# A change to a kernel

A Trainium2 kernel in Tile for eight cores. Each change is traced through the code before it is run; then its result is given, and at the end why.

## The inputs

From the reference program:

~~~python
kernel_name = 'mk_decoder_preln_d1_seqx_r4_a5c9f9'
~~~

The reference program's inputs, by name, type and shape, before any split over the cores:

~~~text
x: bfloat16 [16, 256, 256]
ctx_1024: bfloat16 [16, 256, 256]
L0_attn_w_qkv: bfloat16 [256, 768]
L0_attn_w_out: bfloat16 [256, 256]
L0_attn_b_out: bfloat16 [256]
L0_xattn_ln_media_w: bfloat16 [256]
L0_xattn_ln_media_b: bfloat16 [256]
L0_xattn_ln_lat_w: bfloat16 [256]
L0_xattn_ln_lat_b: bfloat16 [256]
L0_xattn_Wq: bfloat16 [256, 512]
L0_xattn_Wk: bfloat16 [256, 512]
L0_xattn_Wv: bfloat16 [256, 512]
L0_xattn_Wout: bfloat16 [512, 256]
L0_ffn_Wm: bfloat16 [256, 256]
L0_ffn_bm: bfloat16 [256]
L0_ffn_expert_emb: bfloat16 [32, 16]
L0_ffn_W1: bfloat16 [16, 32, 128]
L0_ffn_b1: bfloat16 [16, 128]
L0_ffn_W2: bfloat16 [16, 128, 32]
L0_ffn_b2: bfloat16 [16, 32]
L0_ffn_Wo: bfloat16 [256, 256]
L0_ffn_bo: bfloat16 [256]
~~~

## The kernel

This version passes the check below. Parts that the changes do not touch are left out, as marked.

~~~python
import contextlib
import itertools
import numpy as np
from concourse import bass, mybir
from concourse.kernels.custom_comms.operand import DstId, remote_transfer
from concourse.libnrt import (
    TRN2_NUM_CORES_PER_NODE as NODE,
    PhysicalAddress,
    get_dma_mask_from_physical,
    logical_to_physical_core_id,
)
BF = mybir.dt.bfloat16
F32 = mybir.dt.float32
ALU = mybir.AluOpType
ACTF = mybir.ActivationFunctionType
AX = mybir.AxisListType
EPS = 1e-5
RMAX = 1.0e18
RMIN = 1.0e-18
BIG = 1.0e9
def input_shard_spec():
    sh = (("core_a", "core_b", "hbm"), None, None)
    return {"x": sh, "ctx_1024": sh}
def _const_arrays():
    eye = np.ascontiguousarray((np.eye(128, dtype=np.float32).view(np.uint32) >> 16).astype(np.uint16))
    theta = (1.0 / 10000.0 ** (np.arange(0, 16, 2, dtype=np.float32) / np.float32(16))).astype(np.float32)
    ang = np.outer(np.concatenate([np.arange(j, 256, 2) for j in range(2)]).astype(np.float32), theta)
    d = np.arange(128) % 16
    cf = np.zeros((128, 88), np.float32)
    cf[:, 0:64] = eye.view(np.float32)
    cf[:, 64:80] = -1e-6 * np.arange(16)
    for h in range(8):
        cf[:, 80 + h] = np.arange(128) // 16 == h
    rt = np.zeros((128, 2, 256), np.float32)
    rt[:, 0] = np.cos(ang).T[d % 8]
    rt[:, 1] = np.sin(ang).T[d % 8] * np.where(d < 8, -1.0, 1.0)[:, None]
    ct = np.zeros((128, 256), np.float32)
    for hp in range(4):
        for e in range(16):
            a = e // 6
            ct[32 * hp + e, 32 * a:32 * a + 32] = 1.0
            ct[32 * hp + e, 96 + e] = 1.0
    sel = np.zeros((128, 4, 128), np.float32)
    for hp in range(4):
        sel[32 * hp:32 * hp + 32, hp] = ct[32 * hp:32 * hp + 32, 0:128]
    sel = np.ascontiguousarray((sel.reshape(128, 512).view(np.uint32) >> 16).astype(np.uint16))
    sa = np.zeros((128, 268), np.float32)
    sa[:, 0:256] = sel.view(np.float32)
    for e in range(16):
        for b in range(6):
            sa[96 + e, 256 + b] = 1.0 if e % 6 == b else 0.0
            sa[96 + e, 262 + b] = 0.0 if e % 6 == b else -BIG
    return cf, rt, sa
def kernel(tc, ins, outs):
    nc = tc.nc
# ... lines 56 to 59 left out
    with contextlib.ExitStack() as es:
        pool = lambda n, b, **k: es.enter_context(tc.tile_pool(name=n, bufs=b, **k))
        cp = pool("const", 1)
        wp = pool("work", 2)
# ... lines 64 to 66 left out
        def ps(g, shape, dt=F32):
            t = mmp.tile([128, 512], F32, name=f"mm{g}", tag=f"mm{g}")
            ap = t[:]
            if dt == BF:
                ap = ap.bitcast(BF)
            n = int(np.prod(shape[1:]))
            ap = ap[:, 0:n]
            if len(shape) == 3:
                ap = ap.rearrange("p (a b) -> p a b", a=shape[1])
            elif len(shape) == 4:
                ap = ap.rearrange("p (a b c) -> p a b c", a=shape[1], b=shape[2])
            return ap
        HM = 12
        def ring(pat, **k):
            return wp.tile([128, 1024], BF, name="hm", tag="hm", bufs=HM)[:].rearrange(pat, **k)
        def bg():
            return big.tile([128, 2, 512], F32, name="bgt", tag="bgt")
        def mm(out, l, r, start=True, stop=True):
            nc.tensor.matmul(out, l, r, start=start, stop=stop)
        def wload(name, src, shape, q=None):
            t = cp.tile(shape, BF, name=name)
            (q or nc.sync).dma_start(out=t[:], in_=src)
            return t
        cf = cp.tile([128, 88], F32, name="cf")
        rt = cp.tile([128, 2, 256], F32, name="rt")
        x_sb = [wload("x0", ins["x"][0].rearrange("(p j) d -> p j d", j=2), [128, 2, 256])]
        nc.scalar.dma_start(out=cf[:], in_=cf_d[:])
        wqkv = cp.tile([128, 2, 768], BF, name="wqkv")
# ... lines 95 to 99 left out
        ident = cf[:, 0:64].bitcast(BF)
        nhalf = cp.tile([128, 2], F32, name="nhalf")
        nc.gpsimd.memset(nhalf[:], -0.5)
        warm = cp.tile([128, 2], F32, name="warm")
        nc.scalar.activation(warm[:], nhalf[:], ACTF.Exp)
        zero = cp.tile([128, 512], BF, name="zero")
        nc.vector.memset(zero[:].bitcast(F32), 0.0)
        vec = cp.tile([128, 128], BF, name="vec")
        nc.gpsimd.memset(vec[:].bitcast(F32), 0.0)
        wout = wload("wout", ins["L0_attn_w_out"].rearrange("(c p) n -> p c n", p=128), [128, 2, 256], nc.scalar)
        bout = wload("bout", ins["L0_attn_b_out"][:].unsqueeze(0), [1, 256], nc.scalar)
        for i, n in enumerate(["L0_xattn_ln_media_w", "L0_xattn_ln_media_b", "L0_xattn_ln_lat_w", "L0_xattn_ln_lat_b", "L0_ffn_bm"]):
            nc.sync.dma_start(out=vec[2 * i:2 * i + 2, :], in_=ins[n].rearrange("(c p) -> c p", p=128))
        nc.sync.dma_start(out=vec[10:26, :], in_=ins["L0_ffn_b1"][:, :])
        wk = wload("wk", ins["L0_xattn_Wk"].rearrange("(c p) n -> p c n", p=128), [128, 2, 512])
        wv = wload("wv", ins["L0_xattn_Wv"].rearrange("(c p) n -> p c n", p=128), [128, 2, 512])
        wq = wload("wq", ins["L0_xattn_Wq"].rearrange("(c p) n -> p c n", p=128), [128, 2, 512])
        wo2 = wload("wo2", ins["L0_xattn_Wout"].rearrange("(c p) n -> p c n", p=128), [128, 4, 256])
        wm = wload("wm", ins["L0_ffn_Wm"].rearrange("(c p) n -> p c n", p=128), [128, 2, 256])
        sa = cp.tile([128, 268], F32, name="sa")
        selA = sa[:, 0:256].bitcast(BF).rearrange("p (h m) -> p h m", h=4)
        w1 = cp.tile([128, 2, 16, 128], BF, name="w1")
        w1m = cp.tile([128, 6, 128], BF, name="w1m")
        w2 = cp.tile([128, 6, 3, 32], BF, name="w2")
        b1r = cp.tile([128, 128], BF, name="b1r")
        embD = cp.tile([128, 64], BF, name="embD")
        b2bd = cp.tile([128, 128], BF, name="b2bd")
        def load_ffn():
            for t in (embD[:], b2bd[:], w1m[:].rearrange("p b i -> p (b i)")):
                nc.gpsimd.memset(t.bitcast(F32), 0.0)
            nc.gpsimd.memset(w2[:, 4:6, 2, :], 0.0)
            for a in range(4):
                nc.sync.dma_start(out=embD[32 * a:32 * a + 32, 16 * a:16 * a + 16], in_=ins["L0_ffn_expert_emb"][:, :])
            for a in range(2):
                nc.sync.dma_start(out=w1[32 * a:32 * a + 32, a], in_=ins["L0_ffn_W1"].rearrange("e d i -> d e i"))
            for a in range(3):
                n = min(6, 16 - 6 * a)
                nc.sync.dma_start(out=w2[:, 0:n, a, :], in_=ins["L0_ffn_W2"][6 * a:6 * a + n].rearrange("b i o -> i b o"))
            nc.sync.dma_start(out=sa[:], in_=sa_d[:])
            nc.sync.dma_start(out=b1r[96:112], in_=ins["L0_ffn_b1"][:, :])
            for a in range(3):
                n = min(6, 16 - 6 * a)
                nc.sync.dma_start(out=w1m[32 * a:32 * a + 32, 0:n], in_=ins["L0_ffn_W1"][6 * a:6 * a + n].rearrange("b d i -> d b i"))
            for a in range(4):
                nc.sync.dma_start(out=b2bd[32 * a + 16:32 * a + 32, 32 * a:32 * a + 32], in_=ins["L0_ffn_b2"][:, :])
        wo = cp.tile([128, 2, 256], BF, name="wo")
        bo = cp.tile([1, 256], BF, name="bo")
        va_ = [cp.tile([128, 2, 16, 17], BF, name=f"va{b}") for b in range(2)]
        xv_ = [cp.tile([128, 4, 8, 65], BF, name=f"xv{b}") for b in range(2)]
        RC = cp.tile([128, 2, 2, 24], F32, name="RC")
        ones = cp.tile([128, 1], BF, name="ones")
        ones_r = cp.tile([1, 128], BF, name="ones_r")
        vecT = cp.tile([128, 26], F32, name="vecT")
        b2T = cp.tile([128, 128], BF, name="b2T")
        b2wo = cp.tile([128, 2, 256], BF, name="b2wo")
        wr = ring("p (c n) -> p c n", c=2)
        for i in range(2):
            nc.scalar.copy(wr.rearrange("p c (h y d) -> p c h y d", y=2, d=8)[:, :, :, i, :], wqkv[:, :, 0:512].rearrange("p c (h y d) -> p c h y d", y=2, d=8)[:, :, :, 1 - i, :])
        def setup_x():
            pv = ps(0, [128, 128], BF)
            nc.tensor.transpose(pv, vec[:], ident)
            nc.vector.tensor_copy(vecT[:], pv[:, 0:26])
        def setup_ffn():
            nc.sync.dma_start(out=wo[:], in_=ins["L0_ffn_Wo"].rearrange("(c p) n -> p c n", p=128))
            nc.sync.dma_start(out=bo[:], in_=ins["L0_ffn_bo"][:].unsqueeze(0))
            for b in range(6):
                nc.gpsimd.tensor_scalar(w1m[96:112, b, :], b1r[96:112], sa[96:112, 256 + b:257 + b], sa[96:112, 262 + b:263 + b], op0=ALU.mult, op1=ALU.add)
            pb = ps(1, [128, 128], BF)
            nc.tensor.transpose(pb, b2bd[:], ident)
            nc.vector.tensor_copy(b2T[:], pb)
            pw = ps(1, [128, 2, 256])
            for c in range(2):
                mm(pw[:, c], b2T[:], wo[:, c, :])
            nc.vector.tensor_copy(b2wo[:], pw)
        def set_ones():
            for v in va_:
                nc.gpsimd.memset(v[:, :, :, 16:17], 1.0)
            for v in xv_:
                nc.gpsimd.memset(v[:, :, :, 64:65], 1.0)
            nc.gpsimd.memset(ones[:], 1.0)
            nc.gpsimd.memset(ones_r[:], 1.0)
        hmask = [ring("p (h t) -> p h t", h=4) for _ in range(2)]
        def set_hmask():
            for h in range(8):
                nc.gpsimd.tensor_copy(hmask[h // 4][:, h % 4], cf[:, 80 + h:81 + h].to_broadcast([128, 256]))
        def warm_up(n):
            t = ps(1, [128, 512])
            for _ in range(n):
                mm(t, zero[:, 0:128], zero[:])
        def stats(src, j, mv):
            st = wp.tile([128, 6], F32, name="st", tag="st", bufs=16)
            nc.vector.bn_stats(st[:], src)
            nc.vector.bn_aggr(mv[:, j, :], st[:])
        def ln_factor(mv, tag, double=False):
            ve = wp.tile([128, 2], F32, name="ve", tag="ve" + tag)
            nc.vector.tensor_scalar(ve[:], mv[:, :, 1], 1.0 + EPS if double else 1.0, EPS * EPS if double else EPS, op0=ALU.mult, op1=ALU.add)
            rs = wp.tile([128, 2], F32, name="rs", tag="rs" + tag)
            nc.gpsimd.tensor_tensor(rs[:], ve[:], nhalf[:, 0:2], op=ALU.pow)
            return mv, rs
        def ln_stats(src, tag, factor=True):
            mv = wp.tile([128, 2, 2], F32, name="mv", tag="mv" + tag)
            for j in range(2):
                stats(src[:, j, :], j, mv)
            return ln_factor(mv, tag) if factor else mv
        def ln_apply(b, src, st):
            mv, rs = st
            xn = wp.tile([128, 2, 256], BF, name="xn", tag="xn", bufs=6)
            for j in range(2):
                nc.vector.tensor_scalar(xn[:, j, :], src[:, j, :], mv[:, j, 0:1], rs[:, j:j + 1], op0=ALU.subtract, op1=ALU.mult)
            pt = ps(b, [128, 2, 256], BF)
            for c in range(2):
                for j in range(2):
                    nc.tensor.transpose(pt[:, c, 128 * j:128 * j + 128], xn[:, j, 128 * c:128 * c + 128], ident)
            return pt
        def run(*gens):
            for g in gens:
                for _ in g:
                    pass
        S = [dict() for _ in range(2)]
        def attn_norm(b):
            pt = ln_apply(b, x_sb[b][:], S[b]["st"])
            xnT = wp.tile([128, 2, 256], BF, name="xnT", tag="xnT")
            nc.scalar.copy(xnT[:], pt)
            S[b].update(xnT=xnT, qk=cp.tile([128, 2, 2, 256], BF, name=f"qk{b}"), qT=cp.tile([128, 2, 8, 256], BF, name=f"qT{b}"))
        def attn_qk(b, c2):
            xnT = S[b]["xnT"]
            if (b, c2) == (0, 0):
# ... lines 227 to 240 left out
        def attn_rope(b, c2):
            qk, qT = S[b]["qk"], S[b]["qT"]
            t1 = wp.tile([128, 2, 256], BF, name="t1", tag="t1")
            t2 = wp.tile([128, 2, 256], BF, name="t2", tag="t2")
# ... lines 245 to 251 left out
        def attn_v(b):
            xnT = S[b]["xnT"]
            pvv = ps(b, [128, 2, 256])
            for j in range(2):
                for c in range(2):
                    mm(pvv[:, j], xnT[:, c, 128 * j:128 * j + 128], wqkv[:, c, 512:768], c == 0, c == 1)
            (nc.scalar.copy if b else nc.vector.tensor_copy)(va_[b][:, :, :, 0:16], pvv.rearrange("p j (h d) -> p j h d", d=16))
        def new_P():
            return wp.tile([128, 8192], BF, name="P", tag="P")
        def attn_scores(b):
            P = S[b]["P"] = new_P()
# ... lines 263 to 273 left out
        def safe_block(b, s_ps, n, scale, dsts):
            nm = wp.tile([128, 1], F32, name="snm", tag="snm")
            nc.vector.tensor_reduce(nm[:], s_ps, axis=AX.X, op=ALU.max, negate=True)
            nc.vector.tensor_scalar(nm[:], nm[:], scale, None, op0=ALU.mult)
            e = wp.tile([128, 512], BF, name="sex", tag="sex", bufs=1)
            nc.scalar.activation(e[:, 0:n], s_ps, ACTF.Exp, bias=nm[:], scale=scale)
            pt = ps(b, [128, n], BF)
            for k in range(n // 128):
                nc.tensor.transpose(pt[:, 128 * k:128 * k + 128], e[:, 128 * k:128 * k + 128], ident)
            nc.vector.tensor_copy(dsts, pt.rearrange("p (k q) -> p k q", q=128))
        def attn_scores_safe(b):
            P = S[b]["P"] = new_P()
            qT, kT = S[b]["qT"], S[b]["qk"]
            Pv = P[:].rearrange("p (k h q) -> p k h q", k=2, h=16)
            for j in range(2):
                for h in range(16):
                    c = h // 8
                    sp = ps(b, [128, 256])
                    mm(sp, qT[:, c, h % 8, 128 * j:128 * j + 128], kT[:, c, 1, :])
                    safe_block(b, sp, 256, 0.25, Pv[:, :, h, 128 * j:128 * j + 128])
        def attn_out(b):
# ... lines 295 to 297 left out
            x1 = s["x1"] = rp.tile([128, 2, 256], F32, name="x1", tag="x1")
            os_, oTs = [], []
            for j in range(2):
# ... lines 301 to 309 left out
                o = wp.tile([128, 16, 16], BF, name="o", tag=f"o{b}")
# ... lines 311 to 313 left out
            for j in range(2):
# ... lines 315 to 317 left out
                oT = wp.tile([128, 2, 128], BF, name="oT", tag=f"oT{b}")
# ... lines 319 to 321 left out
            mv = s["zmv"] = wp.tile([128, 2, 2], F32, name="mv", tag="mvz")
# ... lines 323 to 330 left out
        def x_ctx(b, g):
# ... lines 332 to 347 left out
            nc.scalar.copy(xv[:, 0:2, :, 0:64], t[:].rearrange("p k (h d) -> p k h d", d=64))
        def x_k(b, half, m2, g=None, act=False):
            kv, xk = S[b]["kv"], S[b]["xk"]
            pk = ps(b if g is None else g, [128, 2, 256])
            for mi in range(2):
                m = 2 * m2 + mi
                for c in range(2):
                    mm(pk[:, mi, :], wk[:, c, 128 * m:128 * m + 128], kv[:, c, 256 * half:256 * half + 256], c == 0, c == 1)
            (nc.scalar.copy if act else nc.vector.tensor_copy)(xk[:, 2 * m2:2 * m2 + 2, 256 * half:256 * half + 256], pk)
        def x_v(b, half, g=None, act=False):
            kv, xv = S[b]["kv"], S[b]["xv"]
            for k2 in range(2):
                kt = 2 * half + k2
                pvv = ps(b if g is None else g, [128, 512])
                for c in range(2):
                    mm(pvv, kv[:, c, 128 * kt:128 * kt + 128], wv[:, c, :], c == 0, c == 1)
                (nc.scalar.copy if act else nc.vector.tensor_copy)(xv[:, kt, :, 0:64], pvv.rearrange("p (h d) -> p h d", d=64))
                yield
        def x_norm(b):
            s = S[b]
            st = ln_factor(s["zmv"], "z", True)
            yield
            pt = ln_apply(b, s["x1"][:], st)
            yield
            for c in range(2):
                nc.vector.tensor_scalar(s["kv"][:, c, 256:512], pt[:, c, :], vecT[:, 4 + c:5 + c], vecT[:, 6 + c:7 + c], op0=ALU.mult, op1=ALU.add)
            s["xq"] = ring("p (m t) -> p m t", m=4)
            yield
        def x_q(b, m2):
            kv, xq = S[b]["kv"], S[b]["xq"]
            pk = ps(b, [128, 2, 256])
            for mi in range(2):
                m = 2 * m2 + mi
                for c in range(2):
                    mm(pk[:, mi, :], wq[:, c, 128 * m:128 * m + 128], kv[:, c, 256:512], c == 0, c == 1)
            (nc.vector.tensor_copy if m2 or b else nc.scalar.copy)(xq[:, 2 * m2:2 * m2 + 2, :], pk)
        def x_scores(b, k2, m2):
            s = S[b]
            xk, xq = s["xk"], s["xq"]
            Pv = s["P"][:].rearrange("p (h k q) -> p h k q", h=8, k=4)
            for c in (2 * m2, 2 * m2 + 1):
                t = bg()
                for ki in range(2):
                    kt = 2 * k2 + ki
                    for r in range(2):
                        mm(t[:, r, 256 * ki:256 * ki + 256], xk[64 * r:64 * r + 64, c, 128 * kt:128 * kt + 128], xq[64 * r:64 * r + 64, c, :])
                nc.scalar.activation(Pv[:, 2 * c:2 * c + 2, 2 * k2:2 * k2 + 2, :].rearrange("p r k q -> p r (k q)"), t[:], ACTF.Exp, scale=0.125)
                yield
        def x_scores_safe(b):
            s = S[b]
            xk, xq = s["xk"], s["xq"]
            Pv = s["P"][:].rearrange("p (h k q) -> p h k q", h=8, k=4)
            for j in range(2):
                for h in range(8):
                    rows = slice(64 * (h % 2), 64 * (h % 2) + 64)
                    sp = ps(b, [128, 512])
                    mm(sp, xq[rows, h // 2, 128 * j:128 * j + 128], xk[rows, h // 2, :])
                    safe_block(b, sp, 512, 0.125, Pv[:, h, :, 128 * j:128 * j + 128])
        def x_out(b):
            s = S[b]
            xv, x1 = s["xv"], s["x1"]
            Pv = s["P"][:].rearrange("p (h k q) -> p h k q", h=8, k=4)
            x2 = s["x2"]
            o2 = [wp.tile([128, 8, 64], BF, name="xo", tag=f"xo{b}") for _ in range(2)]
            for hh in range(2):
                for j in range(2):
                    po = ps(b, [128, 4, 65])
                    for h4 in range(4):
                        h = 4 * hh + h4
                        for kt in range(4):
                            mm(po[:, h4, :], Pv[:, h, kt, 128 * j:128 * j + 128], xv[:, kt, h, :], kt == 0, kt == 3)
                        if h4 == 1:
                            yield
                    rc = RC[:, b, j, 16 + 4 * hh:20 + 4 * hh]
                    nc.vector.reciprocal(rc, po[:, :, 64])
                    nc.vector.tensor_tensor(o2[j][:, 4 * hh:4 * hh + 4, :], po[:, :, 0:64], rc.unsqueeze(2).to_broadcast([128, 4, 64]), op=ALU.mult)
                    yield
            oTs = []
            for j in range(2):
                pt2 = ps(b, [128, 4, 128], BF)
                for c in range(4):
                    nc.tensor.transpose(pt2[:, c, :], o2[j][:].rearrange("p h d -> p (h d)")[:, 128 * c:128 * c + 128], ident)
                oT = wp.tile([128, 4, 128], BF, name="xoT", tag=f"xoT{b}")
                nc.vector.tensor_copy(oT[:], pt2)
                oTs.append(oT)
                yield
            mv = s["fmv"] = wp.tile([128, 2, 2], F32, name="mv", tag="mvf")
            for j in range(2):
                py = ps(b, [128, 256])
                for c in range(4):
                    mm(py, oTs[j][:, c, :], wo2[:, c, :], c == 0, c == 3)
                nc.vector.tensor_tensor(x2[:, j, :], py, x1[:, j, :], op=ALU.add)
                stats(x2[:, j, :], j, mv)
                yield
        def bad_flag():
            rcf = RC[:].rearrange("p b j h -> p (b j h)")
            fx = wp.tile([128, 2], F32, name="fmx", tag="fmx")
            nc.vector.tensor_reduce(fx[:, 0:1], rcf, axis=AX.X, op=ALU.max)
            nc.vector.tensor_reduce(fx[:, 1:2], rcf, axis=AX.X, op=ALU.min)
            g1 = wp.tile([128, 1], F32, name="fg1", tag="fg1")
            nc.vector.tensor_scalar(g1[:], fx[:, 0:1], RMAX, None, op0=ALU.is_le)
            nc.vector.scalar_tensor_tensor(good[:], fx[:, 1:2].to_broadcast([128, 32]), RMIN, g1[:].to_broadcast([128, 32]), op0=ALU.is_ge, op1=ALU.mult)
            with tc.collective(replica_groups=[list(range(8))], shared_outs=[goods[:]], sems=1) as cc:
                inc = cc.remote_dma_broadcast_einops(goods[:], good[:], remote_sem=cc.sems[0], repeat="R p f -> S p R f")
                cc.wait_inc(cc.sems[0], inc, acquire=[goods[:]])
        def bad_sum():
            pf = ps(0, [128, 256])
            mm(pf[0:1, :], ones[:], goods[:].rearrange("p r f -> p (r f)"))
            ft = wp.tile([1, 1], F32, name="fft", tag="fft")
            nc.vector.tensor_reduce(ft[:], pf[0:1, :], axis=AX.X, op=ALU.add)
            nc.vector.tensor_scalar(fl[:], ft[:], 128.0 * 256 - 0.5, None, op0=ALU.is_lt)
        def rexp(x, tmp):
            nc.scalar.activation(x, x, ACTF.Tanh, scale=0.5)
            nc.vector.tensor_scalar(tmp, x, -1.0, 1.0, op0=ALU.mult, op1=ALU.add)
            nc.vector.reciprocal(tmp, tmp)
            nc.vector.scalar_tensor_tensor(x, x, 1.0, tmp, op0=ALU.add, op1=ALU.mult)
        def ffn_pre(b):
            s = S[b]
            st = ln_factor(s["fmv"], "f")
            yield
            pt = ln_apply(b, s["x2"][:], st)
            fT = wp.tile([128, 2, 256], BF, name="fT", tag="fT")
            nc.vector.tensor_copy(fT[:], pt)
            yield
            ph = ps(b, [128, 2, 256])
            for c2 in range(2):
                for c in range(2):
                    mm(ph[:, c2], wm[:, c, 128 * c2:128 * c2 + 128], fT[:, c, :], c == 0, c == 1)
            for c2 in range(2):
                nc.vector.tensor_scalar(s["hT"][:, c2, :], ph[:, c2], vecT[:, 8 + c2:9 + c2], None, op0=ALU.add)
            yield
        def new_R(bs):
            R = new_P()
            for i, b in enumerate(bs):
                S[b]["t4"] = R[:, 4096 * i:4096 * i + 2048].rearrange("p (h t) -> p h t", h=8)
                S[b]["ohT"] = R[:, 4096 * i + 2048:4096 * i + 3072].rearrange("p (c k t) -> p c k t", c=2, k=2)
                nc.gpsimd.memset(R[96:128, 4096 * i:4096 * i + 2048].bitcast(F32), float(np.array([0x3F803F80], np.uint32).view(np.float32)[0]))
        def ffn_route(b):
            s = S[b]
            hT, t4 = s["hT"], s["t4"]
            pl = ps(b, [128, 16, 16])
            for j in range(2):
                for c in range(2):
                    mm(pl[:, 8 * j + 4 * c:8 * j + 4 * c + 4, :].rearrange("p h e -> p (h e)"), hT[:, c, 128 * j:128 * j + 128], embD[:])
            t4v = t4.rearrange("p (c hp) t -> p hp c t", c=2)
            for hp in range(2 if b == 0 else 0, 4):
                for a in range(3):
                    nc.sync.dma_start(out=t4v[32 * a:32 * a + 32, hp], in_=hT[32 * hp:32 * hp + 32])
            B3 = [128, 16, 16]
            f32 = lambda n, shape: wp.tile(shape, F32, name=n, tag=n, bufs=1)
            L, Lm, E, Et = (f32(n, B3) for n in ("L", "Lm", "E", "Et"))
            mx, w, d, sm = f32("mx", [128, 2, 16]), f32("w", [128, 2, 16]), f32("d12", [128, 16]), f32("sm", [128, 16])
            U = wp.tile([128, 2, 16, 32], BF, name="U", tag="U", bufs=1)
            wide = lambda a: a.unsqueeze(2).to_broadcast(B3)
            nc.vector.tensor_tensor(L[:], pl, cf[:, 64:80].unsqueeze(1).to_broadcast(B3), op=ALU.add)
            nc.vector.tensor_reduce(mx[:, 0], L[:], axis=AX.X, op=ALU.max)
            nc.gpsimd.tensor_tensor(E[:], L[:], wide(mx[:, 0]), op=ALU.subtract)
            nc.vector.tensor_tensor(U[:, 0, :, 0:16], L[:], wide(mx[:, 0]), op=ALU.is_equal)
            nc.vector.scalar_tensor_tensor(Lm[:], U[:, 0, :, 0:16], -3.0e38, L[:], op0=ALU.mult, op1=ALU.add)
            nc.vector.tensor_reduce(mx[:, 1], Lm[:], axis=AX.X, op=ALU.max)
            nc.vector.tensor_tensor(d[:], mx[:, 1], mx[:, 0], op=ALU.subtract)
            rexp(E[:], Et[:])
            rexp(d[:], w[:, 1])
            nc.vector.tensor_tensor(U[:, 1, :, 0:16], Lm[:], wide(mx[:, 1]), op=ALU.is_equal)
            nc.vector.tensor_reduce(sm[:], E[:], axis=AX.X, op=ALU.add)
            nc.vector.reciprocal(w[:, 0], sm[:])
            nc.vector.tensor_tensor(w[:, 1], w[:, 0], d[:], op=ALU.mult)
            for k in range(2):
                nc.vector.tensor_tensor(U[:, k, :, 16:32], U[:, k, :, 0:16], wide(w[:, k]), op=ALU.mult)
            Uw = U[:, :, :, 16:32].rearrange("p k h e -> p (k h) e")
            if b == 0:
                nc.vector.tensor_tensor(s["wd"][:], U[:, 0, :, 16:32], U[:, 1, :, 16:32], op=ALU.add)
            nc.vector.tensor_reduce(s["wa"][:, :, 0:2], Uw[:, :, 0:12].rearrange("p h (a b) -> p h a b", b=6), axis=AX.X, op=ALU.add)
            nc.vector.tensor_reduce(s["wa"][:, :, 2], Uw[:, :, 12:16], axis=AX.X, op=ALU.add)
            s["U"] = U
        def ffn_turn(b):
            U, ohT = S[b]["U"], S[b]["ohT"]
            for hh in range(2):
                pu = ps(1, [128, 2, 256], BF)
                for k in range(2):
                    for j in range(2):
                        nc.tensor.transpose(pu[:, k, 128 * j:128 * j + 128], U[:, k, 8 * j + 4 * hh:8 * j + 4 * hh + 4, :].rearrange("p h e -> p (h e)"), ident)
                nc.vector.tensor_copy(ohT[:, hh], pu)
        def ffn_dense(b):
            s = S[b]
            hT, wd, cmb = s["hT"], s["wd"], s["cmb"]
            acc = wp.tile([128, 2, 4, 32], BF, name="acc", tag="acc", bufs=1)
            for g in range(4):
                y = [ps(b, [128, 4, 4, 32]) for _ in range(2)]
                for ei in range(4):
                    e = 4 * g + ei
                    t = bg()
                    for r in range(2):
                        mm(t[:, r, :], w1[:, r, e, :], hT[:].rearrange("p c t -> p (c t)"))
                    hm = ring("p (r c t) -> p r c t", r=2, c=2)
                    nc.scalar.activation(hm.rearrange("p r c t -> p r (c t)"), t[:], ACTF.Gelu, bias=vecT[:, 10 + e:11 + e])
                    for r in range(2):
                        for j in range(2):
                            for c in range(2):
                                mm(y[r][:, 2 * j + c, ei, :], hm[:, r, c, 128 * j:128 * j + 128], w2[:, e % 6, e // 6, :])
                    yield
                Ym = wp.tile([128, 2, 4, 4, 32], BF, name="Ym", tag="Ym")
                for r in range(2):
                    wv_ = wd[:].rearrange("p (jc hp) e -> p jc hp e", hp=4)[:, :, r, 4 * g:4 * g + 4]
                    nc.vector.tensor_tensor(Ym[:, r], y[r], wv_.unsqueeze(3).to_broadcast([128, 4, 4, 32]), op=ALU.mult)
                y1 = wp.tile([128, 2, 4, 2, 32], BF, name="y1", tag="y1")
                Yv, yv = Ym[:].rearrange("p r g e o -> p (r g) e o"), y1[:].rearrange("p r g e o -> p (r g) e o")
                nc.vector.tensor_tensor(yv, Yv[:, :, 0:2], Yv[:, :, 2:4], op=ALU.add)
                av = acc[:].rearrange("p r g o -> p (r g) o")
                if g == 0:
                    nc.vector.tensor_tensor(av, yv[:, :, 0], yv[:, :, 1], op=ALU.add)
                    continue
                y2 = wp.tile([128, 2, 4, 32], BF, name="y2", tag="y2", bufs=1)
                nc.vector.tensor_tensor(y2[:].rearrange("p r g o -> p (r g) o"), yv[:, :, 0], yv[:, :, 1], op=ALU.add)
                if g < 3:
                    nc.vector.tensor_tensor(acc[:], acc[:], y2[:], op=ALU.add)
                else:
                    nc.vector.tensor_tensor(cmb[:, :, 0:2, :].rearrange("p g r o -> p r g o"), acc[:], y2[:], op=ALU.add)
        def ffn_mask(b, p):
            X = wp.tile([128, 2, 2, 256], BF, name="X", tag="X")
            for hi in range(2):
                h = 2 * p + hi
                t = ps(0 if (b, p > 0) == (1, True) else 1, [128, 2, 256])
                mm(t.rearrange("p k t -> p (k t)"), selA[:, h % 4], S[b]["ohT"][:, h // 4].rearrange("p k t -> p (k t)"))
                nc.vector.tensor_tensor(X[:, hi], t, S[b]["t4"][:, h].unsqueeze(1).to_broadcast([128, 2, 256]), op=ALU.mult)
            return X
        def ffn_mid(b, p, X, bb):
            hm = ring("p (r n) -> p r n", r=2)
            t = bg()
            for hi in range(2):
                mm(t[:, hi, :], w1m[:, bb, :], X[:, hi].rearrange("p k t -> p (k t)"))
            nc.scalar.activation(hm, t[:], ACTF.Gelu)
            return hm
        def ffn_out(b, p, hm):
            wa, cmb = S[b]["wa"], S[b]["cmb"]
            Ym = wp.tile([128, 2, 2, 2, 96], BF, name="Ym", tag="Ym")
            n = 0
# ... lines 585 to 598 left out
            y1 = wp.tile([128, 2, 2, 96], BF, name="y1", tag="y1")
            nc.vector.tensor_tensor(y1[:], Ym[:, :, 0], Ym[:, :, 1], op=ALU.add)
            y2 = wp.tile([128, 2, 2, 32], BF, name="y2m", tag="y2m")
# ... lines 602 to 604 left out
            yield
        def ffn_weigh(b, p, hi, py, Ym):
            nc.vector.tensor_tensor(Ym[:, hi].rearrange("p k j (a o) -> p (k j) a o", o=32), py.rearrange("p k j (a o) -> p (k j) a o", o=32), S[b]["wa"][:].rearrange("p (kj h) a -> p h kj a", h=8)[:, 2 * p + hi].unsqueeze(3).to_broadcast([128, 4, 3, 32]), op=ALU.mult)
        def ffn_masked(seq, X, done, mid=None):
            out, late, end = iter(()), None, iter(())
            for i, (b, p) in enumerate(seq):
# ... lines 611 to 626 left out
            if late[0]:
                go(end)
            run(out, end)
        def ffn_tail(b):
            s = S[b]
            cmb, ohT, x2, ot = s["cmb"], s["ohT"], s["x2"], s["ot"]
            def start(pf, j):
                mm(pf, ones_r[:], bo[:], True, False)
                for k in range(2):
                    for c in range(2):
                        mm(pf, ohT[:, c, k, 128 * j:128 * j + 128], b2wo[:, c, :], False, False)
            if b:
                t = bg()
                pfs = [t[:, j, 0:256] for j in range(2)]
# ... lines 641 to 644 left out
            for j in range(2):
                pc = ps(b, [128, 2, 128], BF)
                for c in range(2):
                    nc.tensor.transpose(pc[:, c, :], cmb[:, 2 * j + c].rearrange("p h o -> p (h o)"), ident)
                cT = wp.tile([128, 2, 128], BF, name="cT", tag="cT", bufs=4)
# ... lines 650 to 662 left out
        again = nc.dram_tensor("again", [2, 7, 128, 512], BF, kind="Internal")
        good = cp.tile([128, 32], BF, name="good")
        fl = cp.tile([1, 1], mybir.dt.int32, name="ffl")
        goods = cp.tile([128, 8, 32], BF, name="goods")
        outv = outs[0].rearrange("(r b) (p j) d -> b j p r d", b=2, j=2)
        def arms():
            for arm in tc.SwitchCoreId([mybir.EngineType.Pool, mybir.EngineType.SP], n=2 * NODE):
                phys = [logical_to_physical_core_id(arm.logical % NODE - arm.logical % 8 + r, arm.node_id_4 & 1, trn_type="TRN2") for r in range(8)]
                rank = arm.logical % 8
                assert phys[rank] == arm.pa.phys
                yield rank, phys, [get_dma_mask_from_physical(p, phys[0]) for p in phys]
        def to_root(cc, rank, phys, masks, sem, src, dst):
            pa = PhysicalAddress.from_phys(phys[0])
            cc.remote_dma_fused([remote_transfer(
                dst_ids=[DstId(rid=pa.rid, pnc=pa.pnc)], dma_engine_mask=masks[rank], remote_sem=sem.sem, src=src, dst=dst)])
# ... lines 678 to 692 left out
        def gather_again(cc):
# ... lines 694 to 696 left out
            for rank, phys, masks in arms():
# ... lines 698 to 700 left out
                else:
                    cc.wait_inc(cc.sems[4], 2 * sum(bin(m).count("1") for m in masks[1:]), acquire=[again[:]])
                    for b in range(2):
                        nc.sync.dma_start(out=outs[0].rearrange("(r b) (p j) d -> b r p (j d)", b=2, j=2)[b, 1:8], in_=again[b])
        for b in range(2):
            S[b].update(
                ot=cp.tile([128, 2, 256], BF, name=f"ot{b}"),
                x2=cp.tile([128, 2, 256], F32, name=f"x2_{b}"),
                kv=cp.tile([128, 2, 512], BF, name=f"kv{b}"),
                xk=cp.tile([128, 4, 512], BF, name=f"xk{b}"),
                xv=xv_[b],
                hT=cp.tile([128, 2, 256], BF, name=f"hT{b}"),
                wd=cp.tile([128, 16, 16], BF, name="wd") if b == 0 else None,
                wa=cp.tile([128, 32, 3], F32, name=f"wa{b}"),
                cmb=cp.tile([128, 4, 4, 32], BF, name=f"cmb{b}"),
            )
        A, X, O, Z, V, U, F, Q = ({} for _ in range(8))
        for b in range(2):
            A[b], O[b], Z[b], U[b], F[b] = attn_scores(b), attn_out(b), x_norm(b), x_out(b), ffn_pre(b)
            X[b] = itertools.chain(*(x_scores(b, k2, m2) for m2 in range(2) for k2 in range(2)))
            V[b] = x_v(b, 1, act=b == 1)
            for c in range(2):
                Q[b, c] = attn_qk(b, c)
        def go(*steps):
            for g in steps:
                next(g, None)
# ... lines 727 to 754 left out
        C = [x_ctx(0, 1), x_ctx(1, 0)]
# ... lines 756 to 769 left out
        go(Z[1])
        go(X[0], X[0], C[1], X[0], X[0], C[1])
        run(Z[1])
        S[1]["P"] = new_P()
        x_q(1, 0)
        run(V[0])
        go(X[1], X[1])
        x_k(1, 1, 0)
        run(U[0])
        x_q(1, 1)
        go(X[1], X[1])
        x_k(1, 1, 1)
        run(X[1])
        run(F[0], V[1])
        load_ffn()
        for g in (A, X, O, Z, V):
            run(*g.values())
        run(U[0], F[0])
        new_R([0, 1])
        ffn_route(0)
        D = ffn_dense(0)
        go(D)
        run(U[1])
        ffn_turn(0)
        run(F[1])
        go(*[D] * 8)
        X0 = [ffn_mask(0, 1), ffn_mask(0, 3)]
        go(*[D] * 3)
        ffn_route(1)
        ffn_turn(1)
        run(D)
        setup_ffn()
        bad_flag()
        every = new_P()[:, 0:7168].rearrange("p (b r j d) -> p b r j d", b=2, r=7, j=2)
        with tc.collective(replica_groups=[list(range(8))], shared_outs=[every, again[:]], sems=5) as cc:
            def done(b):
                yield from ffn_tail(b)
                gather(cc, b)
            ffn_masked([(0, 1), (0, 3)] + [(1, p) for p in range(4)], X0, done, bad_sum)
            bad = nc.values_load(fl[:], min_val=0, max_val=1, skip_runtime_bounds_check_because="the flag is a comparison's result")
            with tc.If(bad != 0, preferred_fallthrough_block=False):
                for b in range(2):
                    attn_scores_safe(b)
                    run(attn_out(b), x_norm(b))
                    S[b]["P"] = new_P()
                    for m2 in range(2):
                        x_q(b, m2)
                        x_k(b, 1, m2)
                    x_scores_safe(b)
                    run(x_v(b, 1), x_out(b), ffn_pre(b))
                    new_R([b])
                    ffn_route(b)
                    ffn_turn(b)
                    if b == 0:
                        run(ffn_dense(0))
                    ffn_masked([(b, p) for p in range(4) if b or p % 2], [], ffn_tail)
                gather_again(cc)
~~~

## The check

Each version is built for the chip and then run in the instruction-level simulator with its race detector on. The run must end, and the outputs must be finite and agree with the reference within bounds. A version can fail by a data race, a semaphore race, a deadlock, NaN or inf, wrong values, a read of memory that it has not written, or a refusal by the build. The simulator fills memory that was never written with NaN and refuses most reads of bytes that still belong to an earlier tile. Tile gives a tile its slot at its first write; tiles of one tag take their slots in the order in which the code first writes them, while other ready work may be reordered; a deadlock over slots is found when the kernel is built.

## Change 1, to the kernel above

~~~diff
--- before.py
+++ after.py
@@ -34,22 +34,21 @@
     rt = np.zeros((128, 2, 256), np.float32)
     rt[:, 0] = np.cos(ang).T[d % 8]
     rt[:, 1] = np.sin(ang).T[d % 8] * np.where(d < 8, -1.0, 1.0)[:, None]
-    ct = np.zeros((128, 256), np.float32)
-    for hp in range(4):
-        for e in range(16):
-            a = e // 6
-            ct[32 * hp + e, 32 * a:32 * a + 32] = 1.0
-            ct[32 * hp + e, 96 + e] = 1.0
-    sel = np.zeros((128, 4, 128), np.float32)
-    for hp in range(4):
-        sel[32 * hp:32 * hp + 32, hp] = ct[32 * hp:32 * hp + 32, 0:128]
-    sel = np.ascontiguousarray((sel.reshape(128, 512).view(np.uint32) >> 16).astype(np.uint16))
-    sa = np.zeros((128, 268), np.float32)
-    sa[:, 0:256] = sel.view(np.float32)
+    ct = np.zeros((16, 128), np.float32)
+    for e in range(16):
+        a = e // 6
+        ct[e, 32 * a:32 * a + 32] = 1.0
+        ct[e, 96 + e] = 1.0
+    sel = np.zeros((128, 8, 128), np.float32)
+    for h in range(8):
+        sel[16 * h:16 * h + 16, h] = ct[0:16, 0:128]
+    sel = np.ascontiguousarray((sel.reshape(128, 1024).view(np.uint32) >> 16).astype(np.uint16))
+    sa = np.zeros((128, 524), np.float32)
+    sa[:, 0:512] = sel.view(np.float32)
     for e in range(16):
         for b in range(6):
-            sa[96 + e, 256 + b] = 1.0 if e % 6 == b else 0.0
-            sa[96 + e, 262 + b] = 0.0 if e % 6 == b else -BIG
+            sa[96 + e, 512 + b] = 1.0 if e % 6 == b else 0.0
+            sa[96 + e, 518 + b] = 0.0 if e % 6 == b else -BIG
     return cf, rt, sa
 def kernel(tc, ins, outs):
     nc = tc.nc
@@ -116,16 +115,16 @@
         wq = wload("wq", ins["L0_xattn_Wq"].rearrange("(c p) n -> p c n", p=128), [128, 2, 512])
         wo2 = wload("wo2", ins["L0_xattn_Wout"].rearrange("(c p) n -> p c n", p=128), [128, 4, 256])
         wm = wload("wm", ins["L0_ffn_Wm"].rearrange("(c p) n -> p c n", p=128), [128, 2, 256])
-        sa = cp.tile([128, 268], F32, name="sa")
-        selA = sa[:, 0:256].bitcast(BF).rearrange("p (h m) -> p h m", h=4)
+        sa = cp.tile([128, 524], F32, name="sa")
+        selA = sa[:, 0:512].bitcast(BF).rearrange("p (h m) -> p h m", h=8)
         w1 = cp.tile([128, 2, 16, 128], BF, name="w1")
         w1m = cp.tile([128, 6, 128], BF, name="w1m")
         w2 = cp.tile([128, 6, 3, 32], BF, name="w2")
         b1r = cp.tile([128, 128], BF, name="b1r")
         embD = cp.tile([128, 64], BF, name="embD")
-        b2bd = cp.tile([128, 128], BF, name="b2bd")
+        b2bd = cp.tile([128, 2, 128], BF, name="b2bd")
         def load_ffn():
-            for t in (embD[:], b2bd[:], w1m[:].rearrange("p b i -> p (b i)")):
+            for t in (embD[:], b2bd[:].rearrange("p c o -> p (c o)"), w1m[:].rearrange("p b i -> p (b i)")):
                 nc.gpsimd.memset(t.bitcast(F32), 0.0)
             nc.gpsimd.memset(w2[:, 4:6, 2, :], 0.0)
             for a in range(4):
@@ -140,18 +139,19 @@
             for a in range(3):
                 n = min(6, 16 - 6 * a)
                 nc.sync.dma_start(out=w1m[32 * a:32 * a + 32, 0:n], in_=ins["L0_ffn_W1"][6 * a:6 * a + n].rearrange("b d i -> d b i"))
-            for a in range(4):
-                nc.sync.dma_start(out=b2bd[32 * a + 16:32 * a + 32, 32 * a:32 * a + 32], in_=ins["L0_ffn_b2"][:, :])
+            for h in range(8):
+                nc.sync.dma_start(out=b2bd[16 * h:16 * h + 16, h // 4, 32 * (h % 4):32 * (h % 4) + 32], in_=ins["L0_ffn_b2"][:, :])
+            nc.sync.dma_start(out=bo[:], in_=ins["L0_ffn_bo"][:].partition_broadcast(128))
         wo = cp.tile([128, 2, 256], BF, name="wo")
-        bo = cp.tile([1, 256], BF, name="bo")
+        bo = cp.tile([128, 256], BF, name="bo")
         va_ = [cp.tile([128, 2, 16, 17], BF, name=f"va{b}") for b in range(2)]
         xv_ = [cp.tile([128, 4, 8, 65], BF, name=f"xv{b}") for b in range(2)]
         RC = cp.tile([128, 2, 2, 24], F32, name="RC")
         ones = cp.tile([128, 1], BF, name="ones")
         ones_r = cp.tile([1, 128], BF, name="ones_r")
         vecT = cp.tile([128, 26], F32, name="vecT")
-        b2T = cp.tile([128, 128], BF, name="b2T")
-        b2wo = cp.tile([128, 2, 256], BF, name="b2wo")
+        b2T = cp.tile([128, 2, 128], BF, name="b2T")
+        b2wo = cp.tile([128, 256], BF, name="b2wo")
         wr = ring("p (c n) -> p c n", c=2)
         for i in range(2):
             nc.scalar.copy(wr.rearrange("p c (h y d) -> p c h y d", y=2, d=8)[:, :, :, i, :], wqkv[:, :, 0:512].rearrange("p c (h y d) -> p c h y d", y=2, d=8)[:, :, :, 1 - i, :])
@@ -161,15 +161,15 @@
             nc.vector.tensor_copy(vecT[:], pv[:, 0:26])
         def setup_ffn():
             nc.sync.dma_start(out=wo[:], in_=ins["L0_ffn_Wo"].rearrange("(c p) n -> p c n", p=128))
-            nc.sync.dma_start(out=bo[:], in_=ins["L0_ffn_bo"][:].unsqueeze(0))
             for b in range(6):
-                nc.gpsimd.tensor_scalar(w1m[96:112, b, :], b1r[96:112], sa[96:112, 256 + b:257 + b], sa[96:112, 262 + b:263 + b], op0=ALU.mult, op1=ALU.add)
-            pb = ps(1, [128, 128], BF)
-            nc.tensor.transpose(pb, b2bd[:], ident)
+                nc.gpsimd.tensor_scalar(w1m[96:112, b, :], b1r[96:112], sa[96:112, 512 + b:513 + b], sa[96:112, 518 + b:519 + b], op0=ALU.mult, op1=ALU.add)
+            pb = ps(1, [128, 2, 128], BF)
+            for c in range(2):
+                nc.tensor.transpose(pb[:, c], b2bd[:, c], ident)
             nc.vector.tensor_copy(b2T[:], pb)
-            pw = ps(1, [128, 2, 256])
+            pw = ps(1, [128, 256])
             for c in range(2):
-                mm(pw[:, c], b2T[:], wo[:, c, :])
+                mm(pw, b2T[:, c], wo[:, c, :], c == 0, c == 1)
             nc.vector.tensor_copy(b2wo[:], pw)
         def set_ones():
             for v in va_:
@@ -380,7 +380,7 @@
                 m = 2 * m2 + mi
                 for c in range(2):
                     mm(pk[:, mi, :], wq[:, c, 128 * m:128 * m + 128], kv[:, c, 256:512], c == 0, c == 1)
-            (nc.vector.tensor_copy if m2 or b else nc.scalar.copy)(xq[:, 2 * m2:2 * m2 + 2, :], pk)
+            (nc.scalar.copy if m2 == b else nc.vector.tensor_copy)(xq[:, 2 * m2:2 * m2 + 2, :], pk)
         def x_scores(b, k2, m2):
             s = S[b]
             xk, xq = s["xk"], s["xq"]
@@ -473,19 +473,22 @@
             for c2 in range(2):
                 for c in range(2):
                     mm(ph[:, c2], wm[:, c, 128 * c2:128 * c2 + 128], fT[:, c, :], c == 0, c == 1)
-            for c2 in range(2):
-                nc.vector.tensor_scalar(s["hT"][:, c2, :], ph[:, c2], vecT[:, 8 + c2:9 + c2], None, op0=ALU.add)
+            nc.vector.tensor_scalar(s["hT"][:, 0, :], ph[:, 0], vecT[:, 8:9], None, op0=ALU.add)
+            if b:
+                nc.vector.tensor_scalar(s["hT"][:, 1, :], ph[:, 1], vecT[:, 9:10], None, op0=ALU.add)
+            else:
+                nc.scalar.activation(s["hT"][:, 1, :], ph[:, 1], ACTF.Identity, bias=vecT[:, 9:10])
             yield
         def new_R(bs):
             R = new_P()
             for i, b in enumerate(bs):
                 S[b]["t4"] = R[:, 4096 * i:4096 * i + 2048].rearrange("p (h t) -> p h t", h=8)
-                S[b]["ohT"] = R[:, 4096 * i + 2048:4096 * i + 3072].rearrange("p (c k t) -> p c k t", c=2, k=2)
+                S[b]["ohT"] = R[:, 4096 * i + 2048:4096 * i + 2816].rearrange("p (k t) -> p k t", k=3)
                 nc.gpsimd.memset(R[96:128, 4096 * i:4096 * i + 2048].bitcast(F32), float(np.array([0x3F803F80], np.uint32).view(np.float32)[0]))
         def ffn_route(b):
             s = S[b]
             hT, t4 = s["hT"], s["t4"]
-            pl = ps(b, [128, 16, 16])
+            pl = ps(1, [128, 16, 16])
             for j in range(2):
                 for c in range(2):
                     mm(pl[:, 8 * j + 4 * c:8 * j + 4 * c + 4, :].rearrange("p h e -> p (h e)"), hT[:, c, 128 * j:128 * j + 128], embD[:])
@@ -495,39 +498,51 @@
                     nc.sync.dma_start(out=t4v[32 * a:32 * a + 32, hp], in_=hT[32 * hp:32 * hp + 32])
             B3 = [128, 16, 16]
             f32 = lambda n, shape: wp.tile(shape, F32, name=n, tag=n, bufs=1)
-            L, Lm, E, Et = (f32(n, B3) for n in ("L", "Lm", "E", "Et"))
+            L, Lm, E = (f32(n, B3) for n in ("L", "Lm", "E"))
+            N, D, tp, tq = (f32(n, [128, 16, 8]) for n in ("N", "D", "tp", "tq"))
             mx, w, d, sm = f32("mx", [128, 2, 16]), f32("w", [128, 2, 16]), f32("d12", [128, 16]), f32("sm", [128, 16])
-            U = wp.tile([128, 2, 16, 32], BF, name="U", tag="U", bufs=1)
+            U, W = (wp.tile([128, 2, 16, 16], BF, name=n, tag=n, bufs=1) for n in "UW")
             wide = lambda a: a.unsqueeze(2).to_broadcast(B3)
             nc.vector.tensor_tensor(L[:], pl, cf[:, 64:80].unsqueeze(1).to_broadcast(B3), op=ALU.add)
             nc.vector.tensor_reduce(mx[:, 0], L[:], axis=AX.X, op=ALU.max)
             nc.gpsimd.tensor_tensor(E[:], L[:], wide(mx[:, 0]), op=ALU.subtract)
-            nc.vector.tensor_tensor(U[:, 0, :, 0:16], L[:], wide(mx[:, 0]), op=ALU.is_equal)
-            nc.vector.scalar_tensor_tensor(Lm[:], U[:, 0, :, 0:16], -3.0e38, L[:], op0=ALU.mult, op1=ALU.add)
+            nc.vector.tensor_tensor(U[:, 0], L[:], wide(mx[:, 0]), op=ALU.is_equal)
+            nc.vector.scalar_tensor_tensor(Lm[:], U[:, 0], -3.0e38, L[:], op0=ALU.mult, op1=ALU.add)
             nc.vector.tensor_reduce(mx[:, 1], Lm[:], axis=AX.X, op=ALU.max)
             nc.vector.tensor_tensor(d[:], mx[:, 1], mx[:, 0], op=ALU.subtract)
-            rexp(E[:], Et[:])
+            nc.scalar.activation(E[:], E[:], ACTF.Tanh, scale=0.5)
+            g = nc.gpsimd
+            g.tensor_tensor(tp[:], E[:, :, 0:8], E[:, :, 8:16], op=ALU.mult)
+            g.tensor_tensor(tq[:], E[:, :, 0:8], E[:, :, 8:16], op=ALU.add)
+            g.tensor_scalar(N[:], tp[:], -1.0, 1.0, op0=ALU.mult, op1=ALU.add)
+            g.tensor_tensor(tq[:], tp[:], tq[:], op=ALU.subtract)
+            g.tensor_scalar(D[:], tq[:], 1.0, None, op0=ALU.add)
+            for m in (4, 2, 1):
+                lo, hi = slice(0, m), slice(m, 2 * m)
+                g.tensor_tensor(tp[:, :, lo], N[:, :, lo], D[:, :, hi], op=ALU.mult)
+                g.tensor_tensor(tq[:, :, lo], N[:, :, hi], D[:, :, lo], op=ALU.mult)
+                g.tensor_tensor(N[:, :, lo], tp[:, :, lo], tq[:, :, lo], op=ALU.add)
+                g.tensor_tensor(D[:, :, lo], D[:, :, lo], D[:, :, hi], op=ALU.mult)
             rexp(d[:], w[:, 1])
-            nc.vector.tensor_tensor(U[:, 1, :, 0:16], Lm[:], wide(mx[:, 1]), op=ALU.is_equal)
-            nc.vector.tensor_reduce(sm[:], E[:], axis=AX.X, op=ALU.add)
-            nc.vector.reciprocal(w[:, 0], sm[:])
+            nc.vector.tensor_tensor(U[:, 1], Lm[:], wide(mx[:, 1]), op=ALU.is_equal)
+            nc.vector.reciprocal(sm[:], N[:, :, 0])
+            nc.vector.scalar_tensor_tensor(w[:, 0], D[:, :, 0], 0.5, sm[:], op0=ALU.mult, op1=ALU.mult)
             nc.vector.tensor_tensor(w[:, 1], w[:, 0], d[:], op=ALU.mult)
             for k in range(2):
-                nc.vector.tensor_tensor(U[:, k, :, 16:32], U[:, k, :, 0:16], wide(w[:, k]), op=ALU.mult)
-            Uw = U[:, :, :, 16:32].rearrange("p k h e -> p (k h) e")
-            if b == 0:
-                nc.vector.tensor_tensor(s["wd"][:], U[:, 0, :, 16:32], U[:, 1, :, 16:32], op=ALU.add)
-            nc.vector.tensor_reduce(s["wa"][:, :, 0:2], Uw[:, :, 0:12].rearrange("p h (a b) -> p h a b", b=6), axis=AX.X, op=ALU.add)
-            nc.vector.tensor_reduce(s["wa"][:, :, 2], Uw[:, :, 12:16], axis=AX.X, op=ALU.add)
+                nc.vector.tensor_tensor(W[:, k], U[:, k], wide(w[:, k]), op=ALU.mult)
+            (nc.gpsimd if b else nc.vector).tensor_tensor(s["wd"][:], W[:, 0], W[:, 1], op=ALU.add)
+            Ww = W[:].rearrange("p k h e -> p (k h) e")
+            nc.vector.tensor_reduce(s["wa"][:, :, 0:2], Ww[:, :, 0:12].rearrange("p h (a b) -> p h a b", b=6), axis=AX.X, op=ALU.add)
+            nc.vector.tensor_reduce(s["wa"][:, :, 2], Ww[:, :, 12:16], axis=AX.X, op=ALU.add)
             s["U"] = U
         def ffn_turn(b):
-            U, ohT = S[b]["U"], S[b]["ohT"]
-            for hh in range(2):
-                pu = ps(1, [128, 2, 256], BF)
-                for k in range(2):
-                    for j in range(2):
-                        nc.tensor.transpose(pu[:, k, 128 * j:128 * j + 128], U[:, k, 8 * j + 4 * hh:8 * j + 4 * hh + 4, :].rearrange("p h e -> p (h e)"), ident)
-                nc.vector.tensor_copy(ohT[:, hh], pu)
+            U, wd, ohT = S[b]["U"], S[b]["wd"], S[b]["ohT"]
+            pu = ps(1, [128, 3, 256], BF)
+            for k in range(3):
+                for j in range(2):
+                    src = U[:, k, 8 * j:8 * j + 8] if k < 2 else wd[:, 8 * j:8 * j + 8]
+                    nc.tensor.transpose(pu[:, k, 128 * j:128 * j + 128], src.rearrange("p h e -> p (h e)"), ident)
+            nc.vector.tensor_copy(ohT, pu)
         def ffn_dense(b):
             s = S[b]
             hT, wd, cmb = s["hT"], s["wd"], s["cmb"]
@@ -552,23 +567,27 @@
                     nc.vector.tensor_tensor(Ym[:, r], y[r], wv_.unsqueeze(3).to_broadcast([128, 4, 4, 32]), op=ALU.mult)
                 y1 = wp.tile([128, 2, 4, 2, 32], BF, name="y1", tag="y1")
                 Yv, yv = Ym[:].rearrange("p r g e o -> p (r g) e o"), y1[:].rearrange("p r g e o -> p (r g) e o")
-                nc.vector.tensor_tensor(yv, Yv[:, :, 0:2], Yv[:, :, 2:4], op=ALU.add)
+                q = nc.gpsimd if g < 3 else nc.vector
+                q.tensor_tensor(yv, Yv[:, :, 0:2], Yv[:, :, 2:4], op=ALU.add)
                 av = acc[:].rearrange("p r g o -> p (r g) o")
                 if g == 0:
-                    nc.vector.tensor_tensor(av, yv[:, :, 0], yv[:, :, 1], op=ALU.add)
+                    q.tensor_tensor(av, yv[:, :, 0], yv[:, :, 1], op=ALU.add)
                     continue
                 y2 = wp.tile([128, 2, 4, 32], BF, name="y2", tag="y2", bufs=1)
-                nc.vector.tensor_tensor(y2[:].rearrange("p r g o -> p (r g) o"), yv[:, :, 0], yv[:, :, 1], op=ALU.add)
+                q.tensor_tensor(y2[:].rearrange("p r g o -> p (r g) o"), yv[:, :, 0], yv[:, :, 1], op=ALU.add)
                 if g < 3:
-                    nc.vector.tensor_tensor(acc[:], acc[:], y2[:], op=ALU.add)
+                    q.tensor_tensor(acc[:], acc[:], y2[:], op=ALU.add)
                 else:
-                    nc.vector.tensor_tensor(cmb[:, :, 0:2, :].rearrange("p g r o -> p r g o"), acc[:], y2[:], op=ALU.add)
+                    q.tensor_tensor(cmb[:, :, 0:2, :].rearrange("p g r o -> p r g o"), acc[:], y2[:], op=ALU.add)
+        def add_bo(b):
+            for j in range(2):
+                nc.gpsimd.tensor_tensor(S[b]["x2"][:, j, :], S[b]["x2"][:, j, :], bo[:], op=ALU.add)
         def ffn_mask(b, p):
             X = wp.tile([128, 2, 2, 256], BF, name="X", tag="X")
             for hi in range(2):
                 h = 2 * p + hi
                 t = ps(0 if (b, p > 0) == (1, True) else 1, [128, 2, 256])
-                mm(t.rearrange("p k t -> p (k t)"), selA[:, h % 4], S[b]["ohT"][:, h // 4].rearrange("p k t -> p (k t)"))
+                mm(t.rearrange("p k t -> p (k t)"), selA[:, h], S[b]["ohT"][:, 0:2].rearrange("p k t -> p (k t)"))
                 nc.vector.tensor_tensor(X[:, hi], t, S[b]["t4"][:, h].unsqueeze(1).to_broadcast([128, 2, 256]), op=ALU.mult)
             return X
         def ffn_mid(b, p, X, bb):
@@ -631,10 +650,7 @@
             s = S[b]
             cmb, ohT, x2, ot = s["cmb"], s["ohT"], s["x2"], s["ot"]
             def start(pf, j):
-                mm(pf, ones_r[:], bo[:], True, False)
-                for k in range(2):
-                    for c in range(2):
-                        mm(pf, ohT[:, c, k, 128 * j:128 * j + 128], b2wo[:, c, :], False, False)
+                mm(pf, ohT[:, 2, 128 * j:128 * j + 128], b2wo[:], True, False)
             if b:
                 t = bg()
                 pfs = [t[:, j, 0:256] for j in range(2)]
@@ -710,7 +726,7 @@
                 xk=cp.tile([128, 4, 512], BF, name=f"xk{b}"),
                 xv=xv_[b],
                 hT=cp.tile([128, 2, 256], BF, name=f"hT{b}"),
-                wd=cp.tile([128, 16, 16], BF, name="wd") if b == 0 else None,
+                wd=cp.tile([128, 16, 16], BF, name=f"wd{b}"),
                 wa=cp.tile([128, 32, 3], F32, name=f"wa{b}"),
                 cmb=cp.tile([128, 4, 4, 32], BF, name=f"cmb{b}"),
             )
@@ -778,7 +794,7 @@
         run(U[0])
         x_q(1, 1)
         go(X[1], X[1])
-        x_k(1, 1, 1)
+        x_k(1, 1, 1, act=True)
         run(X[1])
         run(F[0], V[1])
         load_ffn()
@@ -786,18 +802,20 @@
             run(*g.values())
         run(U[0], F[0])
         new_R([0, 1])
-        ffn_route(0)
         D = ffn_dense(0)
         go(D)
+        ffn_route(0)
         run(U[1])
         ffn_turn(0)
         run(F[1])
-        go(*[D] * 8)
-        X0 = [ffn_mask(0, 1), ffn_mask(0, 3)]
-        go(*[D] * 3)
+        go(*[D] * 6)
         ffn_route(1)
         ffn_turn(1)
+        go(*[D] * 3)
+        X0 = [ffn_mask(0, 1), ffn_mask(0, 3)]
         run(D)
+        for b in range(2):
+            add_bo(b)
         setup_ffn()
         bad_flag()
         every = new_P()[:, 0:7168].rearrange("p (b r j d) -> p b r j d", b=2, r=7, j=2)
@@ -817,6 +835,7 @@
                         x_k(b, 1, m2)
                     x_scores_safe(b)
                     run(x_v(b, 1), x_out(b), ffn_pre(b))
+                    add_bo(b)
                     new_R([b])
                     ffn_route(b)
                     ffn_turn(b)
~~~

### Trace

1. The diff, in order.
 - `_const_arrays`: `ct` becomes [16,128], `sel` [128,8,128], `sa` [128,524]; the mask columns move to 512 and 518.
 - Tiles: `sa`, `selA` (8 heads), `b2bd` [128,2,128], `bo` [128,256], `b2T` [128,2,128], `b2wo` [128,256].
 - `load_ffn`: 8 DMAs into `b2bd`, and a broadcast DMA into `bo`. `setup_ffn`: two transposes into one mm1 bank, then one accumulated pair.
 - `x_q`, `ffn_pre`, `x_k(1,1,1)`: copies move between Scalar and Vector.
 - `new_R`: `ohT` is 3×256. `ffn_route`: `pl` in mm1; new tags N, D, tp, tq, W; GpSimd forms the exponential sum; `wd` for both b.
 - `ffn_turn`: three transposed planes. `ffn_dense`: adds on GpSimd for g<3. New `add_bo`. `ffn_mask` uses `selA[:, h]`. `ffn_tail.start` is one matmul. The driver is reordered; the fallback gains `add_bo(b)`.

2. Constants. 8·128 = 1024 16-bit words view as 512 fp32, so 512+6+6 = 524. `sel[16h+e, h]` holds ones at 32a..32a+31 with a = e//6, and at 96+e. For h=0 the rows are 0–15, for h=7 rows 112–127. `setup_ffn` reads 512+b and 518+b on partitions 96–111, which are the rows the array fills. The line making `sa_d` is left out; it is not guessed at.

3. Does the mask matmul pick the right head? U is [128,2,16,16] with slot 8j+h, because `pl` is filled at 8j+4c+hp and h = 4c+hp. `U[:, k, 8*j:8*j+8]` flattens to 128 columns 16h+e. After the transpose, `ohT` row 16h+e carries the one-hot, and `selA[:, h]` is zero outside rows 16h..16h+15. The rhs `ohT[:,0:2]` is 512 wide, one fp32 bank. Same selection as before.

4. `pu` is 768 bf16, 1536 B, inside one 2 KiB bank. The transposes do not accumulate and their outputs are aligned runs of 128, so each lands at its own address under the Trainium skill's PSUM page. The k=2 plane reads `wd`, now a tile for both b, written in `ffn_route(b)` before `ffn_turn(b)` in every path. `ohT` occupies 2048..2815 of its half of R, all 768 columns written by the copy.

5. The bias product. `b2bd[16h+e, h//4, 32(h%4)+o]` holds b2. Eight DMAs follow a memset of all 256 columns. Transposed, `b2T[32hp+o, c, 16h+e]` is nonzero only for h//4 = c; multiplying by `wo[:, c]` and accumulating with `c == 0, c == 1` gives b2[e]·Wo for head h at row 16h+e. `ohT[:, 2]` has those rows, holding summed weights, so `start` gives Σ w·b2·Wo in one matmul with start=True. The old start ended with stop=False as well, so the later group stays open.

6. Is `bo` still added once? It left PSUM and enters `x2` through `add_bo`. `x2` is also the layernorm input of `ffn_pre`; `run(F[0], V[1])`, `run(U[0], F[0])` and `run(F[1])` all precede `add_bo`, so that norm sees the old value. In the fallback `x_out` rewrites `x2` from `x1`, `ffn_pre` runs, then `add_bo(b)` once. The use of `x2` as residual in `ffn_tail` lies in left-out lines. `bo` is written in `load_ffn`, called after `bo` is bound; the source repeats, the destination names each element once. GpSimd operands are SBUF only.

7. The sum algebra. For a pair a,b of tanh values: N = 1−ab; D = 1+ab−a−b = (1−a)(1−b). (1+a)/(1−a)+(1+b)/(1−b) = 2(1−ab)/D, so the pair sum is 2N/D. The combining trips m = 4, 2, 1 compute N_lo·D_hi + N_hi·D_lo and D_lo·D_hi; both products are taken before N and D are overwritten, and `D` is updated last. Finally w0 = 0.5·D/N, the reciprocal of the sum. At the maximum t = 0; tanh of the others lies in [−1,0], so D stays within 1..65536. Could N reach 0? The pair containing t=0 has N = 1, D ≥ 1, and all terms are nonnegative, so N ≥ 1. No inf.

8. Reads of unwritten bytes in the trees: N and D are written for 8 columns; m=4 touches 0–7, m=2 0–3, m=1 0–1. tp and tq are fully written first. `E` passes GpSimd, Scalar, GpSimd as whole tiles, which Tile orders. Each GpSimd element stays on its partition, so no core reads another core's partitions.

9. PSUM slots. `go(D)` now precedes `ffn_route(0)`. Dense takes two `ps(0)` tiles per group and holds them over four yields. A `ps(0)` in the route might wait for `y`, whose release needs `wd` from the route. The line `pl = ps(1, ...)` removes that; `ffn_turn`, U[1], F[1] and the (0,1), (0,3) masks are on mm1 too.

10. Dense by trips: yield 1 comes in g=0, ei=0. The next 6 calls reach yield 7; the call after yield 4 emits `Ym` with `wd`, after `ffn_route(0)` wrote it. Three more reach yield 10, with `y` of g=2 open while the masks run on mm1. `run(D)` takes the last six and writes `cmb` on Vector at g=3. Bufs=1 tags: route(1) first writes L, U, W after all reads by route(0) and `ffn_turn(0)`, earlier in the code. X takes two tiles, both from `X0`. No cycle appears.

11. `ffn_pre(0)`: Vector reads `ph[:, 0]` and Scalar reads `ph[:, 1]`, both in one bank. Two readers can collide on the chip, as the Trainium skill says on the PSUM page; Tile serializes same-bank pairs of two engines inside one tensor, so these are ordered. Identity with a [128,1] bias is legal and writes bf16 to SBUF.

12. GpSimd in dense reads `Ym`, `y1`, `acc`, `y2` from SBUF; the PSUM operand `y[r]` stays with Vector. Patterns fit: 8 rows of 64 contiguous elements.

13. Space. Growth: sa 1024, b2bd 256, b2T 256, b2wo −512, wd1 512, U and W together 0, Et −1024, four half tiles 2048: net 2560 B. The total cannot be formed because some tiles are left out; the printed ones come to roughly 204 thousand of about 212,800 B. This stays a residual risk, not a finding.

14. Weighing: no fault is established. The riskiest new access is the early start of dense against the route's PSUM tile; `pl = ps(1, [128, 16, 16])` closes it. Second is the changed `x2`, closed by the order of `run(F[1])` before `add_bo`. The forecast is a pass, with space and the unseen `ffn_tail` lines as remaining doubt.

Verdict before the run: it passes the check (chance of passing: 86 in 100).

### Result

The version passed the check.

## Why change 1 passed

A near version deadlocked:

~~~text
concourse.bass_interp.DeadlockException: Deadlock detected!
Tile mm0_1069 (needed by I-1070, InstMatmult from kernel.py::84) is waiting for a slot of tag 'mm0' (without tag= or offset=, a tile's tag is its name) of pool 'mm' (bufs=2); all of that tag's slots are held by mm0_1054, mm0_1055.
If the tiles on a line above must be live at the same time, raise bufs= for their tag or give some of them another tag.
Core 0, ins I-1071, InstMatmult from kernel.py::84 deadlocked waiting for instruction I-1070, InstMatmult from kernel.py::84 to start in instruction I-1071
[cut]
~~~

From that version to this one:

~~~diff
--- before.py
+++ after.py
@@ -489,5 +489,5 @@
             s = S[b]
             hT, t4 = s["hT"], s["t4"]
-            pl = ps(b, [128, 16, 16])
+            pl = ps(1, [128, 16, 16])
             for j in range(2):
                 for c in range(2):
~~~

The easiest place to break is the new driver order: `go(D)` now stands before `ffn_route(0)`. The first call of `D` runs to its first `yield`. By then `y = [ps(b, [128, 4, 4, 32]) for _ in range(2)]` has had both tiles written by matmuls with b = 0, so both are of tag `mm0`. They are released only after their last readers, the `nc.vector.tensor_tensor(Ym[:, r], y[r], ...)` lines. Those also read `wd`, which `ffn_route(0)` writes from values that start at `pl`.

The near version took `pl = ps(b, [128, 16, 16])`, a third `mm0` tile. Its message says that the pool has `bufs=2` and that `mm0_1069` waits while `mm0_1054` and `mm0_1055` hold the slots. The waiting tile is `pl` and the holders are the two `y` tiles. The one line that differs moves only `pl`. The numbers agree if tiles and instructions share one count, as `mm0_1069` and `I-1070` suggest: between `mm0_1055` and `mm0_1069` come the `bgt` tile, two matmuls, the `hm` tile, one activation and eight matmuls, which is 13 entries, 1056 to 1068. `pl` then waits for `y`, `y` for `Ym`, `Ym` for `wd`, and `wd` for `pl`: a cycle.

`pl = ps(1, [128, 16, 16])` moves the tile to `mm1`, so the route can finish and `wd` can free `y`. The passing kernel before the change had `ps(b, ...)` too; there `ffn_route(0)` preceded `D = ffn_dense(0)`, so no `y` tile was held. The deciding rule, that a tile cannot be written while all its tag's slots are held, is in the message; the cycle comes from the code.

On a chip. No chip run of this version is shown, and a pass in the simulator leaves that open.

The trace in hindsight. The forecast was right. Step 9 decided it: it names the two dense tiles, their need of `wd`, and the line that moves the route's tile. It had no printed depth for the pool; the near version's message supplies `bufs=2` and shows that the wait it put as "might" is a real deadlock. Step 10's count holds: 1 + 6 + 3 + 6 = 16 yields, and the call after yield 4 is the first to read `wd`. Step 13's net growth of 2560 B also recounts, and the run settles its doubt: the build found room. The doubt over the left-out `ffn_tail` lines is settled for this run in the simulator.

To carry over. When a generator that holds PSUM tiles across a `yield` is started before the step that produces its operand, check that this step takes no tile of the same tag once all that tag's slots are held.
